# Windowed attention with normalisation, top-two routing and gated expert layers

A Trainium2 kernel in raw Bass, and a series of changes to it. Each change is traced through the code, then its result is given.

The kernel runs sixteen steps of two sequences (512 tokens) through windowed attention in seven units per step, then a second loop over 256-row slot chunks for eight gated experts. In a step, TensorE builds scores in `score_ps` and turned scores in `scoret_ps`, VectorE takes maxima, ScalarE writes `Exp` into `prob`, TensorE forms `o_ps`, VectorE normalises it into `o_sb`, and TensorE gathers the units in `ctx_ps`. Work of neighbouring steps overlaps: while step i runs its units, step i + 1 has its scores taken and step i - 1 has its residual, normalisation and routing done. GpSimd scatters the normalised rows twice, once per chosen expert, into DRAM slots. Within each `nc.Block()`, every cross-engine order is an explicit counting semaphore, with `after` skipping waits whose count is not positive.

## The inputs

The reference program's inputs, by name, type and shape:

~~~text
L0_attn_hidden_states: float32 [32, 256, 128]
L0_attn_Wq: float32 [128, 128]
L0_attn_bq: float32 [128]
L0_attn_Wk: float32 [128, 128]
L0_attn_bk: float32 [128]
L0_attn_Wv: float32 [128, 128]
L0_attn_bv: float32 [128]
L0_attn_Wo: float32 [128, 128]
L0_attn_bo: float32 [128]
L0_attn_pos_bias: float32 [16, 64, 64]
L0_ffn_router_w: float32 [8, 128]
L0_ffn_w_gate: float32 [8, 128, 256]
L0_ffn_w_up: float32 [8, 128, 256]
L0_ffn_w_down: float32 [8, 256, 128]
~~~

## The kernel

This version passes the check below. Parts that the changes do not touch are left out, as marked.

~~~python
from contextlib import ExitStack
import math
import concourse.bass as bass
from concourse import mybir
F32 = mybir.dt.float32
F32R = mybir.dt.float32r
F16 = mybir.dt.float16
BF16 = mybir.dt.bfloat16
U32 = mybir.dt.uint32
I32 = mybir.dt.int32
ALU = mybir.AluOpType
ACT = mybir.ActivationFunctionType
AX_X = mybir.AxisListType.X
P = 128
B, S, DM = 32, 256, 128
H, W, STRIDE = 16, 64, 32
D = DM // H
E, HID = 8, 256
EPS = 1e-5
EULER = 2.718281828459045
SCALE = 1.0 / float(D) ** 0.5
STEPS = B // 2
TOK = 2 * S
TT = TOK // P
CHUNKS = B * S // TOK
HALF = 256
HT = HALF // P
N_TOK = B * S
TOP = 2
ROW = DM + 2
PARTS = N_TOK // HALF
REGION = N_TOK + HALF
FULL = TOP * N_TOK // HALF
SPARE = E - 1
SLOT_CHUNKS = FULL + SPARE
KNOWN = STEPS - 4
FIRST = ((KNOWN + 1) * TOP * TOK - E * (HALF - 1) + HALF - 1) // HALF
REST = SLOT_CHUNKS - FIRST
AHEAD = 8
XBUF = 8
HBUF = 4
RBUF = 8
WBUF = 3
LATE = 2
G = 4
C = 4
UNITS = [(0, 64), (128, 192), (256, 320), (384, 448), (32, 96), (288, 352), (160, 416)]
NU = len(UNITS)
SHARES = [(1.0, 0.5), (0.5, 0.5), (0.5, 1.0 / 3.0), (2.0 / 3.0, 1.0)]
TURNS = NU + 2
def share(first_token):
    w = (first_token % S) // STRIDE
    return 0 if w == 0 else 3 if w == 6 else 2 if w == 5 else 1
def place(j, g):
    return 8 * (j // 2) + 2 * g + j % 2
def build(nc, x, wq, bq, wk, bk, wv, bv, wo, bo, bias, bias_t, rw_t, wg, wu, wd, out):
    scratch = nc.dram_tensor("scratch", (2, 2, 4, C, D * G, TOK), F16, kind="Internal").ap()
    slots = nc.dram_tensor("slots", (E * REGION + SPARE * HALF, ROW), F32, kind="Internal").ap()
    results = nc.dram_tensor("results", (TOP * N_TOK + (E + SPARE) * HALF, DM), F32, kind="Internal").ap()
# ... lines 60 to 62 left out
    with ExitStack() as ctx:
        def sb(name, shape, dt=F32):
            return ctx.enter_context(nc.sbuf_tensor(name, shape, dt))
        def sem(name):
            return ctx.enter_context(nc.semaphore(name))
        bank = [ctx.enter_context(nc.psum_tensor(f"bank{i}", [P, 512], F32)) for i in range(2)]
        score_ps = ctx.enter_context(nc.psum_tensor("score_ps", [P, 2, 512], F32))
        scoret_ps = ctx.enter_context(nc.psum_tensor("scoret_ps", [P, 2, 512], F32))
        o_ps = ctx.enter_context(nc.psum_tensor("o_ps", [P, 512], F32))
        ctx_ps = ctx.enter_context(nc.psum_tensor("ctx_ps", [P, 512], F32))
# ... lines 73 to 76 left out
        diag = sb("diag", [P, 2, 4, 64])
        minus_half = sb("minus_half", [P, TT])
        w_q, w_k, w_v, w_o = (sb(n, [P, P]) for n in ("w_q", "w_k", "w_v", "w_o"))
        b_q, b_k, b_v, b_qs = (sb(n, [P, 1]) for n in ("b_q", "b_k", "b_v", "b_qs"))
        b_o = sb("b_o", [P, P])
        bias_hl = sb("bias_hl", [P, 2, 2, 512], F16)
        wgu_sb = sb("wgu_sb", [P, E, 2, 2 * HID])
        wd_sb = sb("wd_sb", [P, E, 2, P])
        rw_sb = sb("rw_sb", [P, E])
        lane = sb("lane", [P, E])
        counts = sb("counts", [P, 2, E])
        rows_sb = sb("rows_sb", [P, 2, TOP, TT, ROW])
        slot_at = sb("slot_at", [P, 2, TOP * TT], U32)
# ... lines 90 to 93 left out
        def sb(name, shape, dt=F32):
            return attention.enter_context(nc.sbuf_tensor(name, shape, dt))
# ... lines 96 to 100 left out
        v_sb = sb("v_sb", [P, 2, NU, H, 2, D + 1])
        neg_max = sb("neg_max", [P, 2, 2, NU, H // 2])
        maxt_sb = sb("maxt_sb", [NU * H, P], BF16)
        max_rows = sb("max_rows", [P, NU * H // 2, 64], BF16)
        prob = sb("prob", [P, 2, 1024])
        recip = sb("recip", [P, 8, 2])
        o_sb = sb("o_sb", [P, 2, 2, 8, D])
        ctxt_sb = sb("ctxt_sb", [P, TOK])
        res = sb("res", [P, TT, P])
        stats = sb("stats", [P, TT, 6])
        mean_var = sb("mean_var", [P, TT, 2])
        ve = sb("ve", [P, TT])
        rstd = sb("rstd", [P, TT])
# ... lines 114 to 128 left out
        def reuse(tile, taken_up, *shape):
            n = math.prod(shape)
            part = tile[:, taken_up[0]:taken_up[0] + n]
            taken_up[0] += n
            return part.rearrange("p (a b) -> p a b", b=shape[1]) if len(shape) == 2 else part
        products_in = ExitStack()
        blocks = products_in.enter_context(nc.sbuf_tensor("blocks", [P, 2, 2, G, 4, TOK], F16))
        stack = products_in.enter_context(nc.sbuf_tensor("stack", [P, 2, 2, G, TOK], F16))
# ... lines 137 to 163 left out
        ident_made, v_cleared = sem("ident_made"), sem("v_cleared")
        bias_in = sem("bias_in")
        made = sem("made")
        first_constants = sem("first_constants")
# ... lines 168 to 179 left out
        s_stacked = sem("s_stacked")
        t_stacked = sem("t_stacked")
        cleared = sem("cleared")
        rows_cleared = sem("rows_cleared")
        s_ready, max_done = sem("s_ready"), sem("max_done")
        maxt_ps, maxt_ready, rows_in = sem("maxt_ps"), sem("maxt_ready"), sem("rows_in")
        st_ready, exp_done, pv_done = sem("st_ready"), sem("exp_done"), sem("pv_done")
        recip_done, norm_done = sem("recip_done"), sem("norm_done")
        ctx_done, ctxt_ready, wo_ps = sem("ctx_done"), sem("ctxt_ready"), sem("wo_ps")
        res_done, stats_done, mv_done = sem("res_done"), sem("stats_done"), sem("mv_done")
        ve_done, rstd_done, x1_done = sem("ve_done"), sem("rstd_done"), sem("x1_done")
        w_in, rw_in = sem("w_in"), sem("rw_in")
        w_high, w_low, w_ready = sem("w_high"), sem("w_low"), sem("w_ready")
        load_in, xt2_ps = [sem(f"load_in{n}") for n in range(XBUF)], sem("xt2_ps")
        x_high, x_low = sem("x_high"), sem("x_low")
        tables, table_at, filled, made_tables = sem("tables"), sem("table_at"), sem("filled"), sem("made_tables")
# ... lines 196 to 203 left out
        N_QK, N_CONST = 2, 4
        LINKS = 15
        def after(eng, semaphore, count):
            if not isinstance(count, int) or count > 0:
                eng.wait_ge(semaphore, count)
        def settle(eng):
            eng.nop(nofuse=True)
        def there(k):
            return not isinstance(k, int) or k < STEPS
        def all_steps(eng, step):
            for i in range(STEPS):
                step(i, i % 2, i == 0, i == STEPS - 1)
        def store_half(eng, k, par, n):
            eng.wait_ge(halves, 4 * k + 2 * n + 2)
            eng.nop(nofuse=True)
            for c in range(C):
                part = c % 2 if n == 0 else c // 2
                eng.dma_start(scratch[par, n, :, c, :, :].rearrange("j r t -> r j t"),
                              qk_hl[:, n, part, :]).then_inc(scratched, 16)
        def block_in(eng, par, n, j, signal):
            eng.dma_start(blocks[32 * j:32 * j + 32, par, 1 - n, :, j, :],
                          scratch[par, 1 - n, j].rearrange("c (d g) t -> (c d) g t", g=G)).then_inc(signal, 16)
# ... lines 226 to 230 left out
        def scatter(k, n):
            nc.gpsimd.indirect_dma_start(slots, bass.IndirectOffsetOnAxis(ap=slot_at[:, k % 2, n:n + 1], axis=0),
                                         rows_sb[:, k % 2, n // TT, n % TT, :], None).then_inc(scattered[k % 2], 16)
        def table_value(eng, table, s, largest):
            return eng.value_load(table[0:1, s:s + 1], min_val=0, max_val=largest)
        def turned_scores(i, u):
            return scoret_ps if there(i + 1) or u % 2 == 0 else score_ps
        def turned_ps(s):
            return bank[1 if s < 2 * HT * HBUF or s % 2 else 0][:, 0:HALF]
        with nc.Block() as block:
            @block.sync
            def _(sp):
                def load(k, par):
                    after(sp, xt_ps, k)
# ... lines 245 to 257 left out
                sp.dma_start(b_o[:, :], bo.rearrange("(a d) -> a d", a=1).to_broadcast([P, DM])).then_inc(consts_in, 16)
                sp.dma_start(rw_sb[:, :], rw_t).then_inc(rw_in, 16)
                for n, src in ((0, bias), (1, bias_t)):
                    for b in range(2):
                        sp.dma_start(prob[64 * b:64 * b + 64, n, 0:512],
                                     src[:, 512 * b:512 * b + 512]).then_inc(bias_in, 16)
                def halves_out(k, par):
                    after(sp, s_stacked, 80 * (k - 1))
                    settle(sp)
                    after(sp, t_stacked, 80 * (k - 1))
                    settle(sp)
                    for n in range(2):
                        store_half(sp, k, par, n)
                def landed(k):
                    sp.wait_ge(scratched, 16 * 2 * C * (k + 1))
                    settle(sp)
# ... lines 274 to 283 left out
                def stacks_s(k, par):
                    after(sp, s_ready, NU * (k - 1))
                    settle(sp)
                    stacks(k, par, 0, s_stacked)
                def stacks_t(k, par):
                    after(sp, st_ready, NU * (k - 1))
                    settle(sp)
                    stacks(k, par, 1, t_stacked)
                def weights():
                    sp.dma_start(wgu_sb[:, :, 1, 0:HID], wg.rearrange("e d h -> d e h")).then_inc(w_in, 16)
                    sp.dma_start(wgu_sb[:, :, 1, HID:2 * HID], wu.rearrange("e d h -> d e h")).then_inc(w_in, 16)
                    sp.dma_start(wd_sb[:, :, :, :], wd.rearrange("e (n p) d -> p e n d", p=P)).then_inc(w_in, 16)
                def rows(k):
                    after(sp, st_ready, NU * k)
                    settle(sp)
                    sp.wait_ge(maxt_ready, k + 1)
                    settle(sp)
                    for a in range(2):
                        sp.dma_start(max_rows[a:a + 65:64, :, :], maxt_sb[:, 64 * a:64 * a + 64]).then_inc(rows_in, 16)
                def step(i, par, first, last):
                    if there(i + 1):
                        stacks_t(i + 1, 1 - par)
                    if there(i + 2):
                        halves_out(i + 2, par)
                    if there(i + 3):
                        load(i + 3, 1 - par)
                    if there(i + 2):
                        landed(i + 2)
                        stacks_s(i + 2, par)
                    if there(i + 1):
                        rows(i + 1)
# ... lines 315 to 342 left out
                def slots_in(s):
# ... lines 344 to 346 left out
                    sp.dma_start(xin[:, s % XBUF, :, :],
                                 slots[bass.ds(at, HALF), :].rearrange("(p t) c -> p t c", p=P)).then_inc(load_in[s % XBUF], 16)
                sp.wait_ge(st_ready, NU * (STEPS - 1))
                sp.wait_ge(rows_made, KNOWN + 3)
# ... lines 351 to 369 left out
            def _(pool):
                count = [0]
                def link(ins):
                    count[0] += 1
                    ins.then_inc(made, 1)
                    pool.wait_ge(made, count[0])
# ... lines 376 to 413 left out
                def powers(k):
                    pool.wait_ge(neg_done, k + 1)
                    settle(pool)
                    pool.tensor_tensor(expo[:, :], euler[:, :], neg_top[:, :], ALU.pow).then_inc(expo_done, 1)
# ... lines 418 to 441 left out
                def behind(i, u):
                    pool.wait_ge(pv_done, NU * i + u + 1)
                    settle(pool)
                def step(i, par, first, last):
                    if last:
                        make_fill()
                    if i >= 3:
                        pool.wait_ge(st_ready, NU * i + 1)
                        settle(pool)
                        scatter(i - 3, NU)
                    if not first:
                        deviation(i - 1)
                    if there(i + 2):
                        split(i + 2)
                    if i >= 2:
                        routed(i - 2)
                        behind(i, 1)
                        scatter(i - 2, 0)
                    if there(i + 1):
                        add_bias(i + 1, 1 - par)
                    if i >= 2:
                        scatter(i - 2, 1)
                        if last:
                            behind(i, 2)
                            scatter(i - 2, 2)
                            scatter(i - 2, 3)
                        else:
                            for u in range(2, 4):
                                behind(i, u)
                                scatter(i - 2, u)
                    if not first:
                        powers(i - 1)
                    if i == STEPS - 3:
                        table_constants()
                    if last:
                        for n in range(TT, TOP * TT):
                            scatter(i - 2, n)
                        routed(i - 1)
                        for n in range(TOP * TT):
                            scatter(i - 1, n)
                    elif i >= 2:
                        for u in range(4, NU):
                            behind(i, u)
                            scatter(i - 2, u)
# ... lines 486 to 526 left out
            def _(act):
# ... lines 528 to 531 left out
                def xt_copy(k, par):
                    act.wait_ge(xt_ps, k + 1)
                    after(act, v_ps, 2 * (k - 1))
                    act.copy(xt_sb[:, par, :], bank[1][:, :]).then_inc(xt_ready, 1)
                def qk_copy(k):
                    for n, (b, s) in enumerate(((b_qs, SCALE), (b_k, 1.0))):
# ... lines 538 to 540 left out
                def v_copy(k, par, n):
# ... lines 542 to 544 left out
                    for a in range(2):
                        rows = slice(64 * a, 64 * a + 64)
                        last = act.copy(v_sb[rows, par, u0:u1, :, a, 0:D],
                                        bank[n][rows, 0:(u1 - u0) * P].rearrange("p (u h d) -> p u h d", h=H, d=D))
                    last.then_inc(v_copied, 1)
                def x1_copy(k, par):
                    act.wait_ge(x1t_ps, k + 1)
                    act.copy(x1t_sb[:, :], bank[1 if there(k + 1) else 0][:, :]).then_inc(x1t_ready, 1)
                def ctx_copy(k):
                    act.wait_ge(ctx_done, NU * (k + 1))
                    after(act, wo_ps, k)
                    act.activation(ctxt_sb[:, :], ctx_ps[:, :], ACT.Identity, bias=b_v[:, :], scale=1.0).then_inc(ctxt_ready, 1)
                def step(i, par, first, last):
                    if not first:
                        ctx_copy(i - 1)
                    for u in range(NU):
                        act.wait_ge(st_ready, NU * i + u + 1)
                        after(act, pv_done, NU * i + u - 1)
                        act.activation(prob[:, (par + u) % 2, :], turned_scores(i, u)[:, :, :].rearrange("p b c -> p (b c)"),
                                       ACT.Exp).then_inc(exp_done, 1)
                        if u == 0 and there(i + 2):
                            xt_copy(i + 2, par)
                        if u == 1 and there(i + 2):
                            qk_copy(i + 2)
                        if u == 2 and there(i + 1):
                            v_copy(i + 1, 1 - par, 0)
                        if u == (2 if last else 3) and not first:
                            x1_copy(i - 1, 1 - par)
                        if u == 5 and 4 <= i < 4 + E:
                            weights_high(i - 4)
                        if u == 5 and last:
                            act.wait_ge(w_low, E)
                            act.wait_ge(tables, 1)
                            weights_in(0, expert_of(0))
                    if there(i + 1):
                        v_copy(i + 1, 1 - par, 1)
                def weights_high(e):
                    if e == 0:
                        act.wait_ge(w_in, 48)
                    act.copy(wgu_sb[:, e, 0, :].bitcast(F32R), wgu_sb[:, e, 1, :]).then_inc(w_high, 1)
                def expert_of(s):
                    return table_value(act, expert_at, s, E - 1)
                def weights_in(s, e):
                    after(act, up_ps, s + 1 - WBUF)
                    settle(act)
                    act.copy(w_slot[:, s % WBUF, :, :], wgu_sb[:, e, :, :]).then_inc(w_ready, 1)
                def high(s):
                    act.wait_ge(xt2_ps, s + 1)
                    after(act, up_ps, s + 1 - HBUF)
                    settle(act)
                    act.copy(x_hi[:, s % HBUF, :], turned_ps(s)).then_inc(x_high, 1)
                def silu(s):
                    act.wait_ge(gate_ps, s + 1)
                    after(act, h_done, s - 1)
                    act.activation(silu_sb[:, s % 2, :], (score_ps, scoret_ps)[s % 2][:, 0, :], ACT.Silu).then_inc(silu_done, 1)
                xt_copy(0, 0)
                act.wait_ge(bqk_in, 32)
# ... lines 602 to 634 left out
            def _(dve):
                def clear(par):
                    dve.memset(blocks[:, par, :, :, :, :].rearrange("p n g j t -> p (n g j t)").bitcast(F32),
                               0.0).then_inc(cleared, 1)
                clear(0)
                dve.wait_ge(qk_copied, 2)
                dve.wait_ge(halves, 2)
                settle(dve)
                dve.tensor_copy(qk_hl[:, 1, 0, :], qk_f[:, 1, :]).then_inc(halves, 1)
                dve.wait_ge(halves, 3)
                dve.tensor_tensor(qk_hl[:, 1, 1, :], qk_f[:, 1, :], qk_hl[:, 1, 0, :], ALU.subtract).then_inc(halves, 1)
                dve.wait_ge(bias_in, 64)
                dve.tensor_copy(bias_hl[:, :, 0, :], prob[:, :, 0:512]).then_inc(dve_made, 1)
                dve.wait_ge(dve_made, 1)
                dve.tensor_tensor(bias_hl[:, :, 1, :], prob[:, :, 0:512], bias_hl[:, :, 0, :],
                                  ALU.subtract).then_inc(dve_made, 1)
                clear(1)
                def maximum(k, par, v, ps=score_ps):
                    dve.wait_ge(s_ready, NU * k + v + 1)
                    dve.tensor_reduce(neg_max[:, par, :, v, :], ps[:, :, :].rearrange("p b (h k) -> p b h k", k=W),
                                      AX_X, ALU.max, negate=True).then_inc(max_done, 1)
                def max_copy(k):
                    dve.wait_ge(maxt_ps, k + 1)
                    after(dve, rows_in, 32 * k)
                    dve.tensor_copy(maxt_sb[:, :], bank[0][0:NU * H, 0:P]).then_inc(maxt_ready, 1)
                def normalise(i, par, u):
                    n = NU * i + u
                    dve.wait_ge(pv_done, n + 1)
                    o = o_ps[:, 0:144].rearrange("p (h a d) -> p h a d", h=8, a=2)
                    dve.reciprocal(recip[:, :, :], o[:, :, :, D]).then_inc(recip_done, 1)
                    dve.wait_ge(recip_done, n + 1)
                    after(dve, ctx_done, n - 1)
                    dve.tensor_tensor(o_sb[:, (par + u) % 2, :, :, :].rearrange("p a h d -> p h a d"), o[:, :, :, 0:D],
                                      recip[:, :, :].unsqueeze(3).to_broadcast([P, 8, 2, D]), ALU.mult).then_inc(norm_done, 1)
                def residual(k, par):
                    dve.wait_ge(wo_ps, k + 1)
                    dve.wait_ge(xb_ready, k + 1)
                    after(dve, x1_done, k)
                    dve.tensor_tensor(res[:, :, :], bank[0][:, :].rearrange("p (t d) -> p t d", t=TT), xb_sb[:, par, :, :],
                                      ALU.add).then_inc(res_done, 1)
                    dve.wait_ge(res_done, k + 1)
                    for t in range(TT):
                        last = dve.bn_stats(stats[:, t, :], res[:, t, :])
                    last.then_inc(stats_done, 1)
                    dve.wait_ge(stats_done, k + 1)
                    settle(dve)
                    for t in range(TT):
                        last = dve.bn_aggr(mean_var[:, t, :], stats[:, t, :])
                    last.then_inc(mv_done, 1)
                def norm(k):
                    dve.wait_ge(rstd_done, k + 1)
                    after(dve, scattered[k % 2], 16 * TOP * TT * (k // 2))
                    settle(dve)
                    after(dve, x1t_ps, k - 1)
                    settle(dve)
                    for t in range(TT):
                        last = dve.tensor_scalar(rows_sb[:, k % 2, 0, t, 0:DM], res[:, t, :], mean_var[:, t, 0:1],
                                                 rstd[:, t:t + 1], ALU.subtract, ALU.mult)
                    last.then_inc(x1_done, 1)
                    dve.wait_ge(x1_done, k + 1)
                    dve.tensor_copy(rows_sb[:, k % 2, 1, :, 0:DM], rows_sb[:, k % 2, 0, :, 0:DM]).then_inc(rows_made, 1)
                def link(ins, k, n):
                    ins.then_inc(chain, 1)
                    dve.wait_ge(chain, LINKS * k + n)
                    settle(dve)
                def top_two(k):
                    dve.wait_ge(logit_ps, k + 1)
                    settle(dve)
                    link(dve.tensor_copy(logit[:, :, :], bank[1 if there(k + 1) else 0][:, 0:TT * E].rearrange("p (t e) -> p t e", t=TT)), k, 1)
                    for t in range(TT):
                        last = dve.max(top[:, t, :], logit[:, t, :])
                    link(last, k, 2)
                    dve.tensor_scalar(neg_top[:, :].rearrange("p (t c) -> p t c", t=TT), top[:, :, 0:TOP], -1.0, None,
                                      ALU.mult).then_inc(neg_done, 1)
                    for t in range(TT):
                        last = dve.max_index(top_at[:, t, :], top[:, t, :], logit[:, t, :])
                    link(last, k, 3)
                    link(dve.tensor_copy(top_f[:, :, :], top_at[:, :, 0:TOP]), k, 4)
                    for c in range(TOP):
                        last = dve.tensor_tensor(pick[:, c, :, :], lane[:, :].unsqueeze(1).to_broadcast([P, TT, E]),
                                                 top_f[:, :, c:c + 1].to_broadcast([P, TT, E]), ALU.is_equal)
                    link(last, k, 5)
                    link(dve.tensor_tensor(member[:, 0:TT, :], pick[:, 0, :, :], pick[:, 1, :, :], ALU.add), k, 6)
# ... lines 718 to 735 left out
                def places(k, par):
                    dve.wait_ge(rank_ps, k + 1)
                    settle(dve)
                    ranks = bank[0][:, 256:256 + (TT + 1) * E].rearrange("p (t e) -> p t e", t=TT + 1)
                    dve.tensor_tensor(slot_of[:, :, :], ranks[:, 0:TT, :],
                                      counts[:, 1 - par, :].unsqueeze(1).to_broadcast([P, TT, E]), ALU.add)
                    link(dve.tensor_tensor(counts[:, par, :], ranks[:, TT, :], counts[:, 1 - par, :], ALU.add), k, 12)
                    for c in range(TOP):
                        last = dve.tensor_tensor(picked[:, c, :, :], pick[:, c, :, :], slot_of[:, :, :], ALU.mult)
                    link(last, k, 13)
                    link(dve.tensor_reduce(slot_f[:, :], picked[:, :, :, :].rearrange("p c t e -> p (c t) e"), AX_X, ALU.add),
                         k, 14)
                    link(dve.tensor_copy(slot_at[:, k % 2, :], slot_f[:, :]), k, 15)
                def step(i, par, first, last):
                    for u in range(TURNS):
                        if there(i + 1):
                            v = u if first else u + 1
                            if v < NU:
                                maximum(i + 1, 1 - par, v)
                            if u == (NU if first else NU - 1):
                                max_copy(i + 1)
                        if u == NU and there(i + 2):
                            maximum(i + 2, par, 0)
                        if u == 0 and not first:
                            residual(i - 1, 1 - par)
                        if 1 <= u <= NU:
                            normalise(i, par, u - 1)
                        if last and u == 5:
                            places(i - 1, 1 - par)
                        if u == 1 and not first:
                            norm(i - 1)
                        if u == 6 and 4 <= i < 4 + E:
                            weights_low(i - 4)
                        if u == 6 and i == STEPS - 2:
                            count_known(par)
                        if u == 1 and last:
                            place_known_a()
                        if u == (4 if last else 5) and not first:
                            gates(i - 1)
                        if u == (3 if last else 4) and not first:
                            top_two(i - 1)
                        if u == 2 and last:
                            place_known_b()
                        if u == 8 and not (first or last):
                            places(i - 1, 1 - par)
                def weights_low(e):
                    dve.wait_ge(w_high, e + 1)
                    settle(dve)
                    dve.tensor_tensor(wgu_sb[:, e, 1, :], wgu_sb[:, e, 1, :], wgu_sb[:, e, 0, :],
                                      ALU.subtract).then_inc(w_low, 1)
# ... lines 786 to 802 left out
                def place_known_a():
                    tied(dve.tensor_tensor(past, number, cum.unsqueeze(1).to_broadcast([P, FIRST, E]), ALU.is_ge))
                    tied(dve.tensor_reduce(expert_k, past, AX_X, ALU.add))
# ... lines 806 to 862 left out
                def hidden(s):
# ... lines 864 to 866 left out
                    dve.tensor_tensor(h_sb[:, s % HBUF, :, :].rearrange("p c t -> p (c t)"), silu_sb[:, s % 2, :],
                                      (score_ps, scoret_ps)[s % 2][:, 1, :], ALU.mult).then_inc(h_done, 1)
                def scale(s):
                    dve.wait_ge(y_ps, s + 1)
                    after(dve, result_out[s % RBUF], 16 * HT * (s // RBUF))
                    settle(dve)
                    y = (o_ps, ctx_ps)[s % 2]
                    dve.tensor_copy(result_at[s % RBUF][:, :], xin[:, s % XBUF, :, DM + 1])
                    for t in range(HT):
                        last = dve.scalar_tensor_tensor(out=scaled_sb[:, s % RBUF, t, :], in0=y[:, t * P:(t + 1) * P],
                                                        scalar=xin[:, s % XBUF, t, DM:DM + 1], in1=xin[:, s % XBUF, t, 0:DM],
                                                        op0=ALU.mult, op1=ALU.add)
                    last.then_inc(scaled, 1)
                for v in range(NU):
                    maximum(0, 0, v, (score_ps, scoret_ps)[v % 2])
                max_copy(0)
                all_steps(dve, step)
                low(0)
                low(1)
                for s in range(SLOT_CHUNKS):
                    if s >= LATE:
                        scale(s - LATE)
                    hidden(s)
                    if s + 2 < SLOT_CHUNKS:
                        low(s + 2)
                    if s == 1:
                        residual(STEPS - 1, 1)
                    if s == 4:
                        norm(STEPS - 1)
                    if s == 7:
                        top_two(STEPS - 1)
                    if s == 10:
                        gates(STEPS - 1)
                    if s == 11:
                        places(STEPS - 1, 1)
                    if s == 13:
# ... lines 903 to 919 left out
                    if s == 22:
                        fill_experts()
                for s in range(SLOT_CHUNKS - LATE, SLOT_CHUNKS):
                    scale(s)
            @block.tensor
            def _(pe):
# ... lines 926 to 933 left out
                def project_qk(k, par):
                    after(pe, maxt_ready, k - 1)
                    after(pe, res_done, k - 2)
                    pe.wait_ge(xt_ready, k + 1)
                    for n, w in enumerate((w_q, w_k)):
                        if k == 0:
                            pe.wait_ge(w_turned, n + 1)
                        pe.matmul(bank[n][:, :], w[:, :], xt_sb[:, par, :], start=True, stop=True).then_inc(qk_ps, 1)
# ... lines 942 to 960 left out
                def ranks(k):
                    pe.wait_ge(chain, LINKS * k + 6)
                    pe.wait_ge(res_done, k + 1)
                    if there(k + 2):
                        pe.wait_ge(maxt_ready, k + 3)
                    width = (TT + 1) * E
                    m = member[:, :, :].rearrange("p t e -> p (t e)")
                    pe.matmul(bank[0][:, 256:256 + width], tri[:, :], m, start=True, stop=False, skip_group_check=True)
                    for b in range(1, TT + 1):
                        last = pe.matmul(bank[0][:, 256 + b * E:256 + width], ones[:, :], m[:, 0:width - b * E],
                                         start=False, stop=True, skip_group_check=True)
                    last.then_inc(rank_ps, 1)
# ... lines 973 to 993 left out
                def products(ps, par, u, a_of, b_of):
                    for g in range(G):
                        for n in range(2):
                            k = slice(64 * n, 64 * n + 64)
                            for a in range(2):
                                t0 = UNITS[u][a]
                                last = pe.matmul(ps[64 * a:64 * a + 64, n, 2 * g * W:2 * (g + 1) * W],
                                                 stack[k, par, a_of, g, t0:t0 + W],
                                                 blocks[k, par, b_of, g, 2 * n:2 * n + 2, t0:t0 + W],
                                                 start=False, stop=True, skip_group_check=True)
                    return last
                def bias_parts(ps, side):
                    for part in range(2):
                        for n in range(2):
                            k = slice(64 * n, 64 * n + 64)
                            for a in range(2):
                                rows = slice(64 * a, 64 * a + 64)
                                pe.matmul(ps[rows, n, :], fold[k, rows], bias_hl[k, side, part, :],
                                          start=(part == 0), stop=False, skip_group_check=True)
                def bias_s(k, v, ps=score_ps, behind=0):
                    after(pe, max_done, NU * k + v - behind)
                    bias_parts(ps, 0)
                def bias_t(i, u):
                    after(pe, exp_done, NU * i + u - (0 if there(i + 1) or u == 0 else 1))
                    bias_parts(turned_scores(i, u), 1)
                def scores(k, par, v, ps=score_ps):
                    if v == 0:
                        pe.wait_ge(s_stacked, 80 * (k + 1))
                    products(ps, par, v, 0, 1).then_inc(s_ready, 1)
                def scores_t(i, par, u):
                    if u == 0:
                        pe.wait_ge(t_stacked, 80 * (i + 1))
                        pe.wait_ge(rows_in, 32 * (i + 1))
                    for n in range(2):
                        for a in range(2):
                            rows = slice(64 * a, 64 * a + 64)
                            pe.matmul(turned_scores(i, u)[rows, n, :], half[64 * n:64 * n + 64, rows],
                                      max_rows[64 * n:64 * n + 64, 8 * u:8 * u + 8, :].rearrange("p h q -> p (h q)"),
                                      start=False, stop=False, skip_group_check=True)
                    products(turned_scores(i, u), par, u, 1, 0).then_inc(st_ready, 1)
                def values(i, par, u):
                    n = NU * i + u
                    pe.wait_ge(exp_done, n + 1)
                    if u == 0:
                        pe.wait_ge(v_copied, 2 * (i + 1))
                    after(pe, norm_done, n)
                    if u < 3:
                        for pair in range(H // 2):
                            cols = slice(18 * pair, 18 * pair + 18)
                            for quarter in range(4):
                                rows = slice(32 * quarter, 32 * quarter + 32)
                                h, q0 = 2 * pair + quarter // 2, 32 * (quarter % 2)
                                last = pe.matmul(o_ps[rows, cols], prob[:, (par + u) % 2, h * W + q0:h * W + q0 + 32],
                                                 v_sb[:, par, u, h, :, :].rearrange("p a d -> p (a d)"), start=True, stop=True)
                    else:
                        for h in range(H):
                            rows = slice(64 * (h % 2), 64 * (h % 2) + 64)
                            cols = slice(18 * (h // 2), 18 * (h // 2) + 18)
                            last = pe.matmul(o_ps[rows, cols], prob[:, (par + u) % 2, h * W:(h + 1) * W],
                                             v_sb[:, par, u, h, :, :].rearrange("p a d -> p (a d)"), start=True, stop=True)
                    last.then_inc(pv_done, 1)
                def context(i, par, u):
                    pe.wait_ge(norm_done, NU * i + u + 1)
                    if u == 0:
                        after(pe, ctxt_ready, i)
                    settle(pe)
                    for a in range(2):
                        t0 = UNITS[u][a]
                        for e in range(2):
                            rows = slice(64 * e, 64 * e + 64)
                            last = pe.matmul(ctx_ps[rows, t0:t0 + W],
                                             o_sb[:, (par + u) % 2, a, :, :].rearrange("p h d -> p (h d)"),
                                             diag[:, e, share(t0), :], start=(u == 0 and a == 0), stop=(u == NU - 1),
                                             skip_group_check=True)
                    last.then_inc(ctx_done, 1)
                def project_out(k):
                    pe.wait_ge(ctxt_ready, k + 1)
                    if there(k + 1):
# ... lines 1072 to 1077 left out
                def turn_maxima(k, par):
                    pe.wait_ge(max_done, NU * (k + 1))
                    pe.wait_ge(v_copied, 2 * k + 1)
                    pe.transpose(bank[0][0:NU * H, 0:P], neg_max[:, par, :, :, :].rearrange("p n u h -> p (n u h)"),
                                 ident[:, :]).then_inc(maxt_ps, 1)
                def step(i, par, first, last):
                    for u in range(TURNS):
                        if u < NU:
                            if u or first:
                                bias_t(i, u)
                            v = u if first else u + 1
                            if there(i + 1) and v < NU:
                                bias_s(i + 1, v)
                            scores_t(i, par, u)
                            if there(i + 1) and v < NU:
                                scores(i + 1, 1 - par, v)
                        if u == (NU if first else NU - 1) and there(i + 1):
                            turn_maxima(i + 1, 1 - par)
                        if u == 0:
                            if not first:
                                project_out(i - 1)
                            if there(i + 2):
                                turn_x(i + 2, par)
                        if u == NU and there(i + 2):
                            bias_s(i + 2, 0)
                        if u == NU and there(i + 1):
                            project_v(i + 1, 1 - par, 1)
                        if u == NU and there(i + 2):
                            scores(i + 2, par, 0)
                        if u == NU + 1:
                            if there(i + 1):
                                bias_t(i + 1, 0)
                        if u == NU and last:
                            turn(0)
                        if first and u == 2:
                            pe.wait_ge(constants, 1)
                        if u >= 2:
                            context(i, par, u - 2)
                        if last and u == 5:
                            ranks(i - 1)
                        if 1 <= u <= NU:
                            values(i, par, u - 1)
                        if u == 1 and there(i + 2):
                            project_qk(i + 2, par)
                        if u == 2 and there(i + 1):
                            project_v(i + 1, 1 - par, 0)
                        if not first:
                            if u == (2 if last else 3):
                                turn_x1(i - 1, 1 - par)
                            if u == (3 if last else 4):
                                logits(i - 1)
                            if u == 7 and not last:
                                ranks(i - 1)
                def turn(s):
                    pe.wait_ge(load_in[s % XBUF], 16 * (s // XBUF + 1))
                    if s < 2 * HT * HBUF:
                        after(pe, x_low, s)
                    elif s == 2 * HT * HBUF:
                        pe.wait_ge(chain, LINKS * (STEPS - 1) + 12)
                    else:
                        pe.wait_ge(x_low, s - 1)
                    for q in range(HT):
                        last = pe.transpose(turned_ps(s)[:, q * P:(q + 1) * P], xin[:, s % XBUF, q, 0:DM], ident[:, :])
                    last.then_inc(xt2_ps, 1)
                def gate_up(s):
# ... lines 1143 to 1146 left out
                    for n, signal in ((0, gate_ps), (1, up_ps)):
                        for hh in range(2):
                            cols = slice(n * HID + hh * P, n * HID + hh * P + P)
                            out_ps = (score_ps, scoret_ps)[s % 2][:, n, hh * HALF:(hh + 1) * HALF]
                            pe.matmul(out_ps, w_slot[:, w, 0, cols], x_lo[:, b, :], start=True, stop=False)
                            pe.matmul(out_ps, w_slot[:, w, 1, cols], x_hi[:, b, :], start=False, stop=False)
# ... lines 1153 to 1200 left out
        def sb(name, shape, dt=F32):
            return ctx.enter_context(nc.sbuf_tensor(name, shape, dt))
# ... lines 1203 to 1265 left out
def kernel(**inputs):
# ... lines 1267 to 1287 left out
    for name, v in arrays.items():
        v = np.ascontiguousarray(v)
        feeds[f"in_{name}"] = v
        args.append(nc.dram_tensor(f"in_{name}", v.shape, mb.dt.from_np(v.dtype), kind="ExternalInput").ap())
    args.append(nc.dram_tensor("out_0", (B, S, DM), mb.dt.float32, kind="ExternalOutput").ap())
# ... lines 1293 to 1296 left out
~~~

## The check

Each version is built for the chip and then run in the instruction-level simulator with its race detector on. The run must end, and the outputs must be finite and agree with the reference within bounds. A version can fail by a data race (a PSUM bank conflict among them), a semaphore race, a deadlock, NaN or inf, wrong values, a read of memory that it has not written, or a refusal by the build. The simulator fills memory that was never written with NaN and refuses most reads of bytes that still belong to an earlier tile.

## Change 1, to the kernel above

This one passes the check and is taken as given; a later change starts from it.

~~~diff
--- before.py
+++ after.py
@@ -104,7 +104,7 @@
         max_rows = sb("max_rows", [P, NU * H // 2, 64], BF16)
         prob = sb("prob", [P, 2, 1024])
         recip = sb("recip", [P, 8, 2])
-        o_sb = sb("o_sb", [P, 2, 2, 8, D])
+        o_sb = sb("o_sb", [P, 3, 2, 8, D])
         ctxt_sb = sb("ctxt_sb", [P, TOK])
         res = sb("res", [P, TT, P])
         stats = sb("stats", [P, TT, 6])
@@ -183,6 +183,7 @@
         rows_cleared = sem("rows_cleared")
         s_ready, max_done = sem("s_ready"), sem("max_done")
         maxt_ps, maxt_ready, rows_in = sem("maxt_ps"), sem("maxt_ready"), sem("rows_in")
+        seeded = sem("seeded")
         st_ready, exp_done, pv_done = sem("st_ready"), sem("exp_done"), sem("pv_done")
         recip_done, norm_done = sem("recip_done"), sem("norm_done")
         ctx_done, ctxt_ready, wo_ps = sem("ctx_done"), sem("ctxt_ready"), sem("wo_ps")
~~~

## Change 2, on top of change 1

~~~diff
--- before.py
+++ after.py
@@ -80,6 +80,7 @@
         b_q, b_k, b_v, b_qs = (sb(n, [P, 1]) for n in ("b_q", "b_k", "b_v", "b_qs"))
         b_o = sb("b_o", [P, P])
         bias_hl = sb("bias_hl", [P, 2, 2, 512], F16)
+        bias_f = sb("bias_f", [P, 1024])
         wgu_sb = sb("wgu_sb", [P, E, 2, 2 * HID])
         wd_sb = sb("wd_sb", [P, E, 2, P])
         rw_sb = sb("rw_sb", [P, E])
@@ -236,6 +237,8 @@
             return eng.value_load(table[0:1, s:s + 1], min_val=0, max_val=largest)
         def turned_scores(i, u):
             return scoret_ps if there(i + 1) or u % 2 == 0 else score_ps
+        def by_scalar(i, u):
+            return (i, u) != (0, 0) and i < STEPS - 1
         def turned_ps(s):
             return bank[1 if s < 2 * HT * HBUF or s % 2 else 0][:, 0:HALF]
         with nc.Block() as block:
@@ -262,6 +265,8 @@
                     for b in range(2):
                         sp.dma_start(prob[64 * b:64 * b + 64, n, 0:512],
                                      src[:, 512 * b:512 * b + 512]).then_inc(bias_in, 16)
+                for rows in (0, 64):
+                    sp.dma_start(bias_f[rows:rows + 64, :], bias_t).then_inc(bias_in, 16)
                 def halves_out(k, par):
                     after(sp, s_stacked, 80 * (k - 1))
                     settle(sp)
@@ -563,6 +568,10 @@
                         after(act, pv_done, NU * i + u - 1)
                         act.activation(prob[:, (par + u) % 2, :], turned_scores(i, u)[:, :, :].rearrange("p b c -> p (b c)"),
                                        ACT.Exp).then_inc(exp_done, 1)
+                        following = (i, u + 1) if u + 1 < NU else (i + 1, 0)
+                        if by_scalar(*following):
+                            act.wait_ge(exp_done, NU * i + u + 1)
+                            act.copy(scoret_ps[:, :, :].rearrange("p b c -> p (b c)"), bias_f[:, :]).then_inc(seeded, 1)
                         if u == 0 and there(i + 2):
                             xt_copy(i + 2, par)
                         if u == 1 and there(i + 2):
@@ -644,7 +653,7 @@
                 dve.tensor_copy(qk_hl[:, 1, 0, :], qk_f[:, 1, :]).then_inc(halves, 1)
                 dve.wait_ge(halves, 3)
                 dve.tensor_tensor(qk_hl[:, 1, 1, :], qk_f[:, 1, :], qk_hl[:, 1, 0, :], ALU.subtract).then_inc(halves, 1)
-                dve.wait_ge(bias_in, 64)
+                dve.wait_ge(bias_in, 96)
                 dve.tensor_copy(bias_hl[:, :, 0, :], prob[:, :, 0:512]).then_inc(dve_made, 1)
                 dve.wait_ge(dve_made, 1)
                 dve.tensor_tensor(bias_hl[:, :, 1, :], prob[:, :, 0:512], bias_hl[:, :, 0, :],
@@ -661,11 +670,11 @@
                 def normalise(i, par, u):
                     n = NU * i + u
                     dve.wait_ge(pv_done, n + 1)
-                    o = o_ps[:, 0:144].rearrange("p (h a d) -> p h a d", h=8, a=2)
+                    o = o_ps[:, 256 * (n % 2):256 * (n % 2) + 144].rearrange("p (h a d) -> p h a d", h=8, a=2)
                     dve.reciprocal(recip[:, :, :], o[:, :, :, D]).then_inc(recip_done, 1)
                     dve.wait_ge(recip_done, n + 1)
-                    after(dve, ctx_done, n - 1)
-                    dve.tensor_tensor(o_sb[:, (par + u) % 2, :, :, :].rearrange("p a h d -> p h a d"), o[:, :, :, 0:D],
+                    after(dve, ctx_done, n - 2)
+                    dve.tensor_tensor(o_sb[:, n % 3, :, :, :].rearrange("p a h d -> p h a d"), o[:, :, :, 0:D],
                                       recip[:, :, :].unsqueeze(3).to_broadcast([P, 8, 2, D]), ALU.mult).then_inc(norm_done, 1)
                 def residual(k, par):
                     dve.wait_ge(wo_ps, k + 1)
@@ -1025,6 +1034,8 @@
                     if u == 0:
                         pe.wait_ge(t_stacked, 80 * (i + 1))
                         pe.wait_ge(rows_in, 32 * (i + 1))
+                    if by_scalar(i, u):
+                        pe.wait_ge(seeded, NU * i + u)
                     for n in range(2):
                         for a in range(2):
                             rows = slice(64 * a, 64 * a + 64)
@@ -1037,10 +1048,11 @@
                     pe.wait_ge(exp_done, n + 1)
                     if u == 0:
                         pe.wait_ge(v_copied, 2 * (i + 1))
-                    after(pe, norm_done, n)
+                    after(pe, norm_done, n - 1)
+                    first_col = 256 * (n % 2)
                     if u < 3:
                         for pair in range(H // 2):
-                            cols = slice(18 * pair, 18 * pair + 18)
+                            cols = slice(first_col + 18 * pair, first_col + 18 * pair + 18)
                             for quarter in range(4):
                                 rows = slice(32 * quarter, 32 * quarter + 32)
                                 h, q0 = 2 * pair + quarter // 2, 32 * (quarter % 2)
@@ -1049,7 +1061,7 @@
                     else:
                         for h in range(H):
                             rows = slice(64 * (h % 2), 64 * (h % 2) + 64)
-                            cols = slice(18 * (h // 2), 18 * (h // 2) + 18)
+                            cols = slice(first_col + 18 * (h // 2), first_col + 18 * (h // 2) + 18)
                             last = pe.matmul(o_ps[rows, cols], prob[:, (par + u) % 2, h * W:(h + 1) * W],
                                              v_sb[:, par, u, h, :, :].rearrange("p a d -> p (a d)"), start=True, stop=True)
                     last.then_inc(pv_done, 1)
@@ -1063,7 +1075,7 @@
                         for e in range(2):
                             rows = slice(64 * e, 64 * e + 64)
                             last = pe.matmul(ctx_ps[rows, t0:t0 + W],
-                                             o_sb[:, (par + u) % 2, a, :, :].rearrange("p h d -> p (h d)"),
+                                             o_sb[:, (NU * i + u) % 3, a, :, :].rearrange("p h d -> p (h d)"),
                                              diag[:, e, share(t0), :], start=(u == 0 and a == 0), stop=(u == NU - 1),
                                              skip_group_check=True)
                     last.then_inc(ctx_done, 1)
@@ -1084,7 +1096,7 @@
                 def step(i, par, first, last):
                     for u in range(TURNS):
                         if u < NU:
-                            if u or first:
+                            if (u or first) and not by_scalar(i, u):
                                 bias_t(i, u)
                             v = u if first else u + 1
                             if there(i + 1) and v < NU:
@@ -1106,7 +1118,7 @@
                         if u == NU and there(i + 2):
                             scores(i + 2, par, 0)
                         if u == NU + 1:
-                            if there(i + 1):
+                            if there(i + 1) and not by_scalar(i + 1, 0):
                                 bias_t(i + 1, 0)
                         if u == NU and last:
                             turn(0)
~~~

The change has ScalarE copy `bias_f` into `scoret_ps` in place of most `bias_t` matmuls, splits `o_ps` into two halves and rotates `o_sb` over three slots. Two things are to be checked: whether each `seeded` copy lands after the previous `Exp` on columns whose written-bits are set, and whether `values`, `normalise` and `context` agree on halves, slots and the loosened `norm_done` and `ctx_done` counts.

After `Exp` number m - 1, `act.wait_ge(exp_done, NU * i + u + 1)` holds the copy until that `Exp` has finished with `scoret_ps`. The `Exp` had itself waited on `st_ready` for TensorE's last write there. Copies run in unit order from m = 1, so copy m raises `seeded` to m, which is the `NU * i + u` that `scores_t` waits for. Only unit (0, 0) and the last step keep `bias_t`. In (0, 0) part 0 has `start=True` over 512 columns of both banks and all rows, and later matmuls into the tile before the last step have `start=False`. The Trainium skill's PSUM page states that ScalarE writes leave the bits alone and such matmuls add where bits are set, so the copied bias is kept.

Unit n writes 144 columns from `256 * (n % 2)`, and `normalise` reads those. Both halves share one bank, but `context` of n - 1 stands ahead of `values` of n and waits for `norm_done` n. `normalise` fills slot `n % 3` after `ctx_done` n - 2, hence after `context` n - 3, the slot's last reader.

Verdict: it passes the check.

Result: the version passed the check.

## Change 3, to the kernel above

~~~diff
--- before.py
+++ after.py
@@ -80,6 +80,7 @@
         b_q, b_k, b_v, b_qs = (sb(n, [P, 1]) for n in ("b_q", "b_k", "b_v", "b_qs"))
         b_o = sb("b_o", [P, P])
         bias_hl = sb("bias_hl", [P, 2, 2, 512], F16)
+        bias_f = sb("bias_f", [P, 1024])
         wgu_sb = sb("wgu_sb", [P, E, 2, 2 * HID])
         wd_sb = sb("wd_sb", [P, E, 2, P])
         rw_sb = sb("rw_sb", [P, E])
@@ -235,6 +236,8 @@
             return eng.value_load(table[0:1, s:s + 1], min_val=0, max_val=largest)
         def turned_scores(i, u):
             return scoret_ps if there(i + 1) or u % 2 == 0 else score_ps
+        def by_scalar(i, u):
+            return (i, u) != (0, 0) and i < STEPS - 1
         def turned_ps(s):
             return bank[1 if s < 2 * HT * HBUF or s % 2 else 0][:, 0:HALF]
         with nc.Block() as block:
@@ -261,6 +264,8 @@
                     for b in range(2):
                         sp.dma_start(prob[64 * b:64 * b + 64, n, 0:512],
                                      src[:, 512 * b:512 * b + 512]).then_inc(bias_in, 16)
+                for rows in (0, 64):
+                    sp.dma_start(bias_f[rows:rows + 64, :], bias_t).then_inc(bias_in, 16)
                 def halves_out(k, par):
                     after(sp, s_stacked, 80 * (k - 1))
                     settle(sp)
@@ -1111,12 +1116,12 @@
                             turn(0)
                         if first and u == 2:
                             pe.wait_ge(constants, 1)
+                        if 1 <= u <= NU:
+                            values(i, par, u - 1)
                         if u >= 2:
                             context(i, par, u - 2)
                         if last and u == 5:
                             ranks(i - 1)
-                        if 1 <= u <= NU:
-                            values(i, par, u - 1)
                         if u == 1 and there(i + 2):
                             project_qk(i + 2, par)
                         if u == 2 and there(i + 1):
~~~

The change loads `bias_t` into a new tile `bias_f` with two more transfers on `bias_in`, adds an uncalled `by_scalar`, and issues `values` ahead of `context` in each turn. Two things are to be checked: whether `dve.wait_ge(bias_in, 64)` proves that all four transfers into `prob` have landed, and whether `values` before `context` leaves no wait cycle through `norm_done` and `ctx_done`.

`sp` now starts six transfers in a row that each add 16 to `bias_in`: four into the quarters of `prob[:, :, 0:512]` and two into `bias_f`, 96 in all, with no wait between them. VectorE still waits with `dve.wait_ge(bias_in, 64)` and then copies all four quarters into `bias_hl`. The Trainium skill's DMA page states that completion does not follow issue order and that transfers in flight on one semaphore can fill each other's count. The first four give 64, but so do the third to the sixth, with both quarters of `prob[:, 0, 0:512]` still missing. The count no longer says which transfers have landed.

`values` of n waits for `norm_done` n, so for `normalise` n - 1, which waits for `ctx_done` n - 2, that is `context` up to n - 3. Earlier turns had already issued `context` n - 2, so no circle closes there. `by_scalar` has no caller. The fault is the `bias_in` wait, which either set of transfers can satisfy: a semaphore race.

Verdict: it fails with a semaphore race.

Result: the version failed with a semaphore race.

~~~text
SemaphoreRace: DVE (I-6278) waits for semaphore $115 bias_in >= 64, which can be met by SP (I-64) (incremented it to 16), SP (I-65) (incremented it to 32), SP (I-66) (incremented it to 48), SP (I-67) (incremented it to 64) and also by SP (I-66) (incremented it to 48), SP (I-67) (incremented it to 64), SP (I-68) (incremented it to 80), SP (I-69) (incremented it to 96): on hardware the wait may pass after either.
~~~

## Change 4, on top of change 2

~~~diff
--- before.py
+++ after.py
@@ -105,7 +105,7 @@
         max_rows = sb("max_rows", [P, NU * H // 2, 64], BF16)
         prob = sb("prob", [P, 2, 1024])
         recip = sb("recip", [P, 8, 2])
-        o_sb = sb("o_sb", [P, 3, 2, 8, D])
+        o_sb = sb("o_sb", [P, 2, 2, 8, D])
         ctxt_sb = sb("ctxt_sb", [P, TOK])
         res = sb("res", [P, TT, P])
         stats = sb("stats", [P, TT, 6])
@@ -670,11 +670,11 @@
                 def normalise(i, par, u):
                     n = NU * i + u
                     dve.wait_ge(pv_done, n + 1)
-                    o = o_ps[:, 256 * (n % 2):256 * (n % 2) + 144].rearrange("p (h a d) -> p h a d", h=8, a=2)
+                    o = o_ps[:, 0:144].rearrange("p (h a d) -> p h a d", h=8, a=2)
                     dve.reciprocal(recip[:, :, :], o[:, :, :, D]).then_inc(recip_done, 1)
                     dve.wait_ge(recip_done, n + 1)
-                    after(dve, ctx_done, n - 2)
-                    dve.tensor_tensor(o_sb[:, n % 3, :, :, :].rearrange("p a h d -> p h a d"), o[:, :, :, 0:D],
+                    after(dve, ctx_done, n - 1)
+                    dve.tensor_tensor(o_sb[:, (par + u) % 2, :, :, :].rearrange("p a h d -> p h a d"), o[:, :, :, 0:D],
                                       recip[:, :, :].unsqueeze(3).to_broadcast([P, 8, 2, D]), ALU.mult).then_inc(norm_done, 1)
                 def residual(k, par):
                     dve.wait_ge(wo_ps, k + 1)
@@ -701,6 +701,7 @@
                         last = dve.tensor_scalar(rows_sb[:, k % 2, 0, t, 0:DM], res[:, t, :], mean_var[:, t, 0:1],
                                                  rstd[:, t:t + 1], ALU.subtract, ALU.mult)
                     last.then_inc(x1_done, 1)
+                def double(k):
                     dve.wait_ge(x1_done, k + 1)
                     dve.tensor_copy(rows_sb[:, k % 2, 1, :, 0:DM], rows_sb[:, k % 2, 0, :, 0:DM]).then_inc(rows_made, 1)
                 def link(ins, k, n):
@@ -774,6 +775,8 @@
                             places(i - 1, 1 - par)
                         if u == 1 and not first:
                             norm(i - 1)
+                        if u == 2 and not first:
+                            double(i - 1)
                         if u == 6 and 4 <= i < 4 + E:
                             weights_low(i - 4)
                         if u == 6 and i == STEPS - 2:
@@ -903,6 +906,7 @@
                         residual(STEPS - 1, 1)
                     if s == 4:
                         norm(STEPS - 1)
+                        double(STEPS - 1)
                     if s == 7:
                         top_two(STEPS - 1)
                     if s == 10:
@@ -1048,11 +1052,10 @@
                     pe.wait_ge(exp_done, n + 1)
                     if u == 0:
                         pe.wait_ge(v_copied, 2 * (i + 1))
-                    after(pe, norm_done, n - 1)
-                    first_col = 256 * (n % 2)
+                    after(pe, norm_done, n)
                     if u < 3:
                         for pair in range(H // 2):
-                            cols = slice(first_col + 18 * pair, first_col + 18 * pair + 18)
+                            cols = slice(18 * pair, 18 * pair + 18)
                             for quarter in range(4):
                                 rows = slice(32 * quarter, 32 * quarter + 32)
                                 h, q0 = 2 * pair + quarter // 2, 32 * (quarter % 2)
@@ -1061,7 +1064,7 @@
                     else:
                         for h in range(H):
                             rows = slice(64 * (h % 2), 64 * (h % 2) + 64)
-                            cols = slice(first_col + 18 * (h // 2), first_col + 18 * (h // 2) + 18)
+                            cols = slice(18 * (h // 2), 18 * (h // 2) + 18)
                             last = pe.matmul(o_ps[rows, cols], prob[:, (par + u) % 2, h * W:(h + 1) * W],
                                              v_sb[:, par, u, h, :, :].rearrange("p a d -> p (a d)"), start=True, stop=True)
                     last.then_inc(pv_done, 1)
@@ -1075,7 +1078,7 @@
                         for e in range(2):
                             rows = slice(64 * e, 64 * e + 64)
                             last = pe.matmul(ctx_ps[rows, t0:t0 + W],
-                                             o_sb[:, (NU * i + u) % 3, a, :, :].rearrange("p h d -> p (h d)"),
+                                             o_sb[:, (par + u) % 2, a, :, :].rearrange("p h d -> p (h d)"),
                                              diag[:, e, share(t0), :], start=(u == 0 and a == 0), stop=(u == NU - 1),
                                              skip_group_check=True)
                     last.then_inc(ctx_done, 1)
@@ -1099,10 +1102,9 @@
                             if (u or first) and not by_scalar(i, u):
                                 bias_t(i, u)
                             v = u if first else u + 1
+                            scores_t(i, par, u)
                             if there(i + 1) and v < NU:
                                 bias_s(i + 1, v)
-                            scores_t(i, par, u)
-                            if there(i + 1) and v < NU:
                                 scores(i + 1, 1 - par, v)
                         if u == (NU if first else NU - 1) and there(i + 1):
                             turn_maxima(i + 1, 1 - par)
~~~

The change returns `o_ps` to one region and `o_sb` to two slots, moves the second copy of `norm` into `double`, and issues `scores_t` ahead of `bias_s`. Two things are to be checked: whether `scores_t` can meet its `seeded`, `t_stacked` and `rows_in` waits without the work now behind it, and whether every reader of the second `rows_sb` copy waits on `rows_made`.

`bias_s` waits on `max_done` and calls `bias_parts`, whose matmuls carry no `.then_inc`; `scores`, which raises `s_ready`, already stood behind `scores_t`. No signal therefore moves behind it. `seeded` m follows `Exp` m - 1, which needs `st_ready` m and `pv_done` m - 2, both from earlier turns. `t_stacked` and `rows_in` for step i come from `stacks_t(i, ...)` and `rows(i)`. Their waits on `st_ready` reach only `NU * i`, and `maxt_ready` i + 1 follows `turn_maxima` for i, issued before step i. Where both run, `bias_s` writes `score_ps` and `scores_t` writes `scoret_ps`.

`double(k)` keeps the `x1_done` wait, the copy and the `rows_made` increment together. Steps 1 to 15 call it for k = 0 to 14 and `s == 4` for k = 15, so 16 increments remain and count k + 1 still means copy k is written. No reader or reader's wait is altered. `x1_done` was raised before the copy already, so it never covered it. `double(k)` also still precedes `top_two(k)` and `places(k)` on VectorE, and follows `norm(k)`'s `scattered` wait that frees the rows.

Verdict: it passes the check.

Result: the version passed the check.

## Change 5, on top of change 2

~~~diff
--- before.py
+++ after.py
@@ -1061,7 +1061,7 @@
                     else:
                         for h in range(H):
                             rows = slice(64 * (h % 2), 64 * (h % 2) + 64)
-                            cols = slice(first_col + 18 * (h // 2), first_col + 18 * (h // 2) + 18)
+                            cols = slice(18 * (h // 2), 18 * (h // 2) + 18)
                             last = pe.matmul(o_ps[rows, cols], prob[:, (par + u) % 2, h * W:(h + 1) * W],
                                              v_sb[:, par, u, h, :, :].rearrange("p a d -> p (a d)"), start=True, stop=True)
                     last.then_inc(pv_done, 1)
@@ -1075,7 +1075,7 @@
                         for e in range(2):
                             rows = slice(64 * e, 64 * e + 64)
                             last = pe.matmul(ctx_ps[rows, t0:t0 + W],
-                                             o_sb[:, (NU * i + u) % 3, a, :, :].rearrange("p h d -> p (h d)"),
+                                             o_sb[:, (par + u) % 2, a, :, :].rearrange("p h d -> p (h d)"),
                                              diag[:, e, share(t0), :], start=(u == 0 and a == 0), stop=(u == NU - 1),
                                              skip_group_check=True)
                     last.then_inc(ctx_done, 1)
@@ -1124,12 +1124,12 @@
                             turn(0)
                         if first and u == 2:
                             pe.wait_ge(constants, 1)
+                        if 1 <= u <= NU:
+                            values(i, par, u - 1)
                         if u >= 2:
                             context(i, par, u - 2)
                         if last and u == 5:
                             ranks(i - 1)
-                        if 1 <= u <= NU:
-                            values(i, par, u - 1)
                         if u == 1 and there(i + 2):
                             project_qk(i + 2, par)
                         if u == 2 and there(i + 1):
~~~

The change has `values` write the first columns of `o_ps` for units from three on, has `context` read `o_sb` by `(par + u) % 2`, and issues `values` before `context`. Two things are to be checked: whether `values` writes the `o_ps` columns that `normalise` reads for each `n`, and whether `context` reads the `o_sb` slot that `normalise` filled for that unit.

For u of three or more, `values` now writes columns 0 to 143, while `normalise` reads from `256 * (n % 2)`: n = 3 is written at 0 and read at 256. `context` reads slot `(par + u) % 2` while `normalise` fills `n % 3`: n = 2 is filled in slot 2 and read from slot 0. Both give wrong values, but only from n = 2 on. The new order breaks earlier, at n = 1.

`o_ps` is 512 fp32 values per partition, one bank. In step 0, turn 2, `values` for n = 1 has `after(pe, norm_done, n - 1)` with count 0, so no wait is issued. `context` for n = 0, which waits for `norm_done` 1, now stands behind it. `bias_s` in that turn waits for `max_done` 9, raised by a `maximum` that VectorE issues before `normalise` of n = 0. Nothing orders that `normalise`'s reads of `o_ps` before the matmuls into column 256 onward. The Trainium skill's PSUM page states that disjoint columns of one bank and quadrant still collide, so this data race harms a chip too.

Verdict: it fails with a data race.

Result: the version failed with a data race.

~~~text
PsumBankConflict: PSUM bank conflict (core 0): PE WRITE(o_ps) and the earlier DVE READ(o_ps) both use PSUM bank 6, partitions 0-31, and nothing orders them: the earlier instruction is DVE instruction #18 and engine PE is only synchronized with DVE instructions through #16. Two engines may not access one 2048-byte PSUM bank within the same 32-partition quadrant at the same time, reads included and whether or not their bytes overlap (here partitions 0-127 on DVE and 0-31 on PE): the bank is one single-ported RAM per partition and the hardware does not arbitrate. On trn2 the NEFF runs to completion and NRT reports TRAINIUM_NC_ERROR_TYPE_PSUM_COLLISION (NRT_EXEC_COMPLETED_WITH_ERR, code 1004), a colliding read can return corrupted data and a colliding Activation or DVE write is mostly dropped; measured for every pairing of a PE write, an Activation read or write and a DVE read or write in one block, clean across quadrants and across banks. Order the two with a semaphore wait, or put them on different banks. (neuron-cc's scheduler fences such pairs, in a pass concourse does not run; Tile serializes the accesses to each PSUM bank.)
[cut]
~~~
